# Chunked gated linear-attention block followed by a quantized feed-forward layer

A Trainium2 kernel in raw Bass, and a series of changes to it. Each change is traced through the code, then its result is given.

The kernel walks the sequence in 128-row chunks. Every engine queue runs the same `slot(b, c)` schedule of `POS` positions, in which the feed-forward units trail the attention part by `LAG` chunks. For each chunk, Vector builds gate exponents in `ex`, Scalar turns them into `fac` with one Exp, Pool and Vector scale and update the recurrent `state`, and the tensor queue fills the PSUM banks. In rows of `nrm`, `ex` and `fac` the head columns are ordered by parity `e` and then by `r`, except that in the kernel below row 2 of `ex` and `fac` holds the heads of parity `e` in columns 0:PR of partition half `e`; `state` keeps parity `e` on partition half `e`. No automatic scheduling is used: counted semaphores such as `fac_ready`, `hint_ready` and `st_a` order the queues, and startup constants are counted on `c_dve`, `c_gcopy` and `c_wg`.

## The inputs

The reference program's inputs, by name, type and shape:

~~~text
x: float32 [8, 1024, 512]
ctx_1024: float32 [8, 1024, 512]
L0_xattn_igate_w: float32 [8, 1536]
L0_xattn_igate_b: float32 [8]
L0_xattn_fgate_w: float32 [8, 1536]
L0_xattn_fgate_b: float32 [8]
L0_xattn_ln_scale: float32 [512]
L0_ffn_ln_gamma: float32 [512]
L0_ffn_ln_beta: float32 [512]
L0_ffn_fc1_q: int32 [512, 2048]
L0_ffn_fc1_scales: float32 [4, 2048]
L0_ffn_fc1_bias: float32 [2048]
L0_ffn_fc2_q: int32 [2048, 512]
L0_ffn_fc2_scales: float32 [16, 512]
L0_ffn_fc2_bias: float32 [512]
~~~

## The kernel

This version passes the check below. Parts that the changes do not touch are left out, as marked.

~~~python
from contextlib import ExitStack
import concourse.bass as bass
from concourse import mybir
P = 128
ALU = mybir.AluOpType
ACT = mybir.ActivationFunctionType
F32 = mybir.dt.float32
F32R = mybir.dt.float32r
I32 = mybir.dt.int32
LN_EPS = 1e-5
NORM_EPS = 1e-6
NEG = -1e30
ATANH = [0.33333130962, 0.20014333164, 0.13950958323, 0.14223834211]
LAG = 5
def build(nc, x, ctx, igate_w, igate_b, fgate_w, fgate_b, ln_scale, gamma, beta,
          q1, s1, b1, q2, s2, b2, out):
    B, S, D = x.shape
    NH = igate_w.shape[0]
    DH = D // NH
    PR = NH // 2
    KT = D // P
    F = q1.shape[1]
    NJ = F // P
    CB = S // P
    NG = B * CB
    HC = 4
    R = HC * P
    NU = NJ * NG // HC
    UB = NJ * CB // HC
    UPS = NJ // HC
    POS = 4 * UPS
    VW = DH + 1
# ... lines 33 to 36 left out
    resid = nc.dram_tensor("resid_scratch", [NG * P, D], F32, kind="Internal").ap()
    with ExitStack() as es:
        def sb(name, shape, dt=F32):
            return es.enter_context(nc.sbuf_tensor(name, shape, dt))
        def pb(name):
            return es.enter_context(nc.psum_tensor(name, [P, 512], F32))
        def sem(name):
            return es.enter_context(nc.semaphore(name))
# ... lines 45 to 131 left out
        def wait(eng, semaphore, value):
            if not isinstance(value, int) or value > 0:
                eng.wait_ge(semaphore, value)
        def count7(b, c):
            return (CB - 1) * (b + c // CB) + min(c % CB + 1, CB - 1)
        def chunk_in(b, c):
            return not isinstance(b, int) or 0 <= CB * b + c < NG
        def unit_in(b, u):
            return not isinstance(b, int) or 0 <= UB * b + u < NU
        def slots(eng, slot):
            for c in range(CB - 1):
                slot(0, c)
            with eng.Fori(1, B) as b:
                for c in range(-1, CB - 1):
                    slot(b, c)
            for c in range(-1, LAG + 1):
                slot(B, c)
        def rows(eng, b, c):
            row = (CB * b + c) * P
            return bass.ds(row if isinstance(row, int) else eng.snap(row), P)
        def hv(t2d, e, w=DH):
            return t2d.rearrange("p (r e d) -> p r e d", e=2, d=w)[:, :, e, :]
        w1_pieces = [(kt, slice(nb * 512, nb * 512 + 512)) for nb in range(F // 512) for kt in range(KT)]
        assert len(w1_pieces) == NJ
        def piece_at(b, c, pos, first):
            i = (POS * c + pos - first) // 4
            return isinstance(b, int) and b == 0 and (pos - first) % 4 == 0 and 0 <= i < NJ, i
        @block.sync
        def _(sp):
# ... lines 161 to 166 left out
            for gb, c0 in ((igate_b, 0), (fgate_b, NH)):
                sp.dma_start(gbraw[:, c0:c0 + NH],
                             gb.rearrange("(o h) -> o h", o=1).broadcast_to([P, NH])).then_inc(l_const, 16)
            sp.dma_start(s1raw, s1.rearrange("k (j p) -> (k j) p", p=P)).then_inc(l_s1c, 16)
            for g in range(2):
                sp.dma_start(xin[:, g, :], xf[rows(sp, 0, g), :]).then_inc(l_x[g], 16)
                sp.dma_start(vaug[:, g, :, 1:1 + P],
                             cf[rows(sp, 0, g), :].rearrange("p (r d) -> p r d", d=P)).then_inc(l_ctx[g], 16)
            sp.dma_start(lnsc[:, :], ln_scale.rearrange("(o d) -> o d", o=1).broadcast_to([P, D])).then_inc(l_const, 16)
            sp.dma_start(b2h[:, :], b2.rearrange("(o d) -> o d", o=1).broadcast_to([P, D])).then_inc(l_const, 16)
            sp.dma_start(gcol[:, :], gamma.rearrange("(k p) -> p k", p=P), allow_slow_non_contiguous=True).then_inc(l_bias, 16)
            sp.dma_start(bcol[:, :], beta.rearrange("(k p) -> p k", p=P), allow_slow_non_contiguous=True).then_inc(l_bias, 16)
            sp.dma_start(b1c[:, :], b1.rearrange("(k p) -> p k", p=P), allow_slow_non_contiguous=True).then_inc(l_bias, 16)
            def slot(b, c):
                g = CB * b + c
                for pos in range(POS):
                    due, i = piece_at(b, c, pos, 0)
                    if due:
                        k, cols = w1_pieces[i]
                        wait(sp, w_one, i - 1)
                        sp.dma_start(rin[:, i % 2, :].bitcast(I32), q1[k * P:(k + 1) * P, cols]).then_inc(l_q1[i % 2], 16)
                    due, i = piece_at(b, c, pos, 1)
                    if due:
                        wait(sp, w_raw, i)
                        sp.dma_start(rin[:, 2, :].bitcast(I32), q2[i * P:(i + 1) * P, :]).then_inc(l_q2, 16)
                        sp.dma_start(rin[:, 3, :], s2[i:i + 1, :].broadcast_to([P, D])).then_inc(l_s2, 16)
                    if pos == 6 and chunk_in(b, c + 1) and not (isinstance(b, int) and g == 0):
                        src = rows(sp, b, c + 1)
                        wait(sp, s["cs_psum"], g + 1)
                        sp.dma_start(vaug[:, (c + 1) % 2, :, 1:1 + P],
                                     cf[src, :].rearrange("p (r d) -> p r d", d=P)
                                     ).then_inc(l_ctx[(c + 1) % 2], 16)
                        wait(sp, s["x1_ready"], g)
                        sp.dma_start(xin[:, (c + 1) % 2, :], xf[src, :]).then_inc(l_x[(c + 1) % 2], 16)
                    if pos == 15 and chunk_in(b, c - 1):
                        dst = rows(sp, b, c - 1)
                        if c % HC == 0:
                            wait(sp, st_r, 16 * (g - HC))
                        wait(sp, s["r_ready"], g)
                        sp.dma_start(resid[dst, :], hx[:, :]).then_inc(st_r, 16)
                    if pos == 15 and c % HC == 1 and unit_in(b, UPS * (c - LAG) - NJ):
                        n = g // HC - 2 if isinstance(b, int) else 2 * b + c // HC - 2
                        for m in range(HC):
                            dst = rows(sp, b, c + m - LAG - HC)
                            wait(sp, z_free, HC * n + m + 1)
                            sp.dma_start(of[dst, :], rin[:, m, :]).then_inc(rin_left[m], 16)
                if c % HC == 0 and unit_in(b, UPS * (c + 1 - LAG) - NJ):
                    n = g // HC - 2 if isinstance(b, int) else 2 * b + c // HC - 2
                    for m in range(HC):
                        wait(sp, rin_left[m], 16 * (n + 1))
                        sp.dma_start(rin[:, m, :], resid[rows(sp, b, c + m - 2 * HC), :]).then_inc(l_rin[m], 16)
# ... lines 218 to 221 left out
        def _(pool):
# ... lines 223 to 241 left out
            def rsqrt(src, dst, ready, done, value):
                wait(pool, ready, value)
                pool.tensor_tensor(dst, src, neghalf[:, 0:src.shape[-1]], ALU.pow).then_inc(done, 1)
            rsqrt(xmv[:, 2:3], xmv[:, 3:4], s["x_eps"], s["x_rstd"], 1)
            negfill = pool.to_reg(NEG)
            def slot(b, c):
                g = CB * b + c
                for pos in range(POS):
                    u = UPS * (c - LAG) + pos // 4
                    if pos == 7 and chunk_in(b, c - 1):
                        rsqrt(omv[:, 2:4], omv[:, 4:6], s["o_eps"], s["o_rstd"], g)
                    if pos % 4 == 3 and unit_in(b, u):
                        wait(pool, part_dve, 2 * (UB * b + u) + 2)
                        pool.tensor_tensor(ybuf[:, u % 2, :], ybuf[:, u % 2, :], vhalf[:, :], ALU.add
                                           ).then_inc(v_ready, 1)
                    if pos == 3 and chunk_in(b, c - 1):
                        rsqrt(hmv[:, 2:3], hmv[:, 3:4], s["h_eps"], s["h_rstd"], g)
                    if pos == 10 and chunk_in(b, c + 1):
                        rsqrt(xmv[:, 2:3], xmv[:, 3:4], s["x_eps"], s["x_rstd"], g + 2)
                    if pos == 0 and chunk_in(b, c - 1) and c % CB > 1:
                        pool.tensor_tensor(state[:, :, :], state[:, :, :],
                                           fac[:, 2, 0:PR].unsqueeze(2).broadcast_to([P, PR, VW]), ALU.mult
                                           ).then_inc(s["st_a"], 1)
                    if pos == 2 and chunk_in(b, c - 1):
                        wait(pool, s["rec_ready"], g)
                        wait(pool, s["h_evac"], g)
                        for e in range(2):
                            last = pool.tensor_tensor(
                                hv(hx[:, :], e), hv(hx[:, :], e),
                                nrm[:, 1, e * PR:e * PR + PR].unsqueeze(2).broadcast_to([P, PR, DH]), ALU.mult)
                        last.then_inc(s["h_ready"], 1)
                    if pos % 4 == 2 and unit_in(b, u - 1):
                        wait(pool, yhi_ready, UB * b + u)
                        pool.tensor_tensor(ylo[:, (u - 1) % 4, :], ybuf[:, (u - 1) % 2, :],
                                          yhi[:, (u - 1) % 4, :].bitcast(F32), ALU.subtract).then_inc(ylo_ready, 1)
                    if pos == 12:
                        if chunk_in(b, c):
                            wait(pool, s["argA"], g + 1)
                            wait(pool, s["argB"], g + 1)
                            pool.tensor_tensor(carry[:, :], neghalf[:, 0:1], neghalf[:, 0:1], ALU.add)
                    if pos == 13 and chunk_in(b, c):
                        dm = dmat[:, :, :, :].rearrange("p e r t -> p (e r) t")
                        pool.affine_select(out=dm, in_=dm, compare_op=ALU.is_ge, fill=negfill, base=0,
                                           pattern=[[0, NH], [1, P]], channel_multiplier=-1
                                           ).then_inc(s["masked"], 1)
                        if c % CB == 0:
                            pool.memset(hint[:, :, :, :], 0.0).then_inc(s["hint_ready"], 1)
                        else:
                            wait(pool, s["hint_raw"], count7(b, c - 1))
                            wait(pool, s["fac_ready"], g + 1)
                            for e in range(2):
                                last = pool.tensor_tensor(
                                    hint[:, e, :, :], hint[:, e, :, :],
                                    fac[:, 0, e * PR:(e + 1) * PR].unsqueeze(2).broadcast_to([P, PR, VW]), ALU.mult)
                            last.then_inc(s["hint_ready"], 1)
                        if c % CB != CB - 1:
                            wait(pool, s["upd_psum"], count7(b, c - 1))
                            wait(pool, s["fac_ready"], g + 1)
# ... lines 300 to 304 left out
                    if pos == 14:
                        if chunk_in(b, c - 1):
                            wait(pool, s["r_a"], g)
                            pool.tensor_tensor(hx[:, :], hx[:, :], b2h[:, :], ALU.add).then_inc(s["r_ready"], 1)
            slots(pool, slot)
        @block.scalar
        def _(act):
# ... lines 312 to 314 left out
            act.activation(wg[:, KT:2 * KT, :].rearrange("p k h -> p (k h)"),
                           bankA[:, KT * 2 * NH:2 * KT * 2 * NH], ACT.Copy).then_inc(c_gcopy, 1)
            act.activation(s1c[:, :], bankB[:, 0:KT * NJ], ACT.Copy).then_inc(c_gcopy, 1)
            def slot(b, c):
                g = CB * b + c
                for pos in range(POS):
                    u = UPS * (c - LAG) + pos // 4
                    j = u % NJ
                    if pos % 4 == 0 and unit_in(b, u):
                        U = UB * b + u
                        wait(act, fc1_part, 4 * U + 1)
                        wait(act, ylo_ready, U - 1)
                        act.activation(ybuf[:, u % 2, :], ypsum[0][:, :], ACT.Identity, bias=b1c[:, j:j + 1],
                                       scale=s1c[:, j:j + 1]).then_inc(part_act, 1)
                    if pos % 4 == 1 and unit_in(b, u - 1):
                        U = UB * b + u - 1
# ... lines 331 to 333 left out
                    if pos % 4 == 2 and unit_in(b, u):
                        U = UB * b + u
                        wait(act, fc1_part, 4 * U + 3)
                        wait(act, v_ready, U)
                        act.activation(vhalf[:, :], ypsum[0][:, :], ACT.Copy,
                                       scale=s1c[:, 2 * NJ + j:2 * NJ + j + 1]).then_inc(part_act, 1)
                    due, i = piece_at(b, c, pos, 3)
                    if due:
# ... lines 342 to 377 left out
                    if pos == 11 and chunk_in(b, c - 1):
# ... lines 379 to 386 left out
                        if k == 0:
                            wait(act, fc1_part, 4 * NJ * (n - 1))
                        act.activation(hhi[:, n_par, :, k * P:(k + 1) * P], hstage[:, :, :], ACT.Copy
                                       ).then_inc(hhi_ready, 1)
                    if pos == 13 and chunk_in(b, c):
                        wait(act, s["ex_ready"], g + 1)
                        wait(act, s["hint_ready"], g)
                        wait(act, s["kg_ready"], count7(b, c - 1))
                        act.activation(fac[:, :, :], ex[:, :, :], ACT.Exp).then_inc(s["fac_ready"], 1)
                        wait(act, s["masked"], g + 1)
                        act.activation(dmat[:, :, :, :], dmat[:, :, :, :], ACT.Exp).then_inc(s["d_ready"], 1)
                    if pos % 4 == 2 and unit_in(b, u - 1):
                        U = UB * b + u - 1
# ... lines 400 to 405 left out
        def _(dve):
            def mean_var(src, st, mv, mvs, eps, value, scale=1.0):
                dve.bn_stats(st[:, :], src)
                dve.drain()
                dve.bn_aggr(mv[:, 0:2], st[:, :]).then_inc(mvs, 1)
                wait(dve, mvs, value)
                dve.tensor_scalar(mv[:, 2:3], mv[:, 1:2], LN_EPS, scale, ALU.add, ALU.mult).then_inc(eps, 1)
            def x_stats(b, c):
                g = CB * b + c
                wait(dve, l_x[c % 2], 16 * (4 * b + c // 2 + 1))
                mean_var(xin[:, c % 2, :], xst, xmv, s["x_mv"], s["x_eps"], g + 1, float(DH))
            def q_norm(b, c):
                g = CB * b + c
                wait(dve, s["x_rstd"], g + 1)
                wait(dve, s["qT_psum"], g)
                dve.tensor_scalar(qn[:, :], xin[:, c % 2, :], xmv[:, 0:1], xmv[:, 3:4], ALU.subtract, ALU.mult
                                  ).then_inc(s["qn_ready"], 1)
            dve.memset(ats[:, :].bitcast(F32), 0.0).then_inc(c_dve, 1)
            dve.memset(ex[:, :, :], 0.0).then_inc(c_dve, 1)
            x_stats(0, 0)
            dve.wait_ge(c_sel, 2)
            dve.tensor_copy(sel[:, :], sel32[:, :]).then_inc(c_dve, 1)
            dve.wait_ge(l_const, 64)
            for e in range(2):
                dve.tensor_copy(gbias[:, :].rearrange("p (g e r) -> p g e r", g=2, e=2)[:, :, e, :],
                                gbraw[:, :].rearrange("p (g r e) -> p g r e", g=2, e=2)[:, :, :, e]).then_inc(c_dve, 1)
            dve.tensor_scalar(b2h[:, :], b2h[:, :], 0.5, None, ALU.mult).then_inc(c_dve, 1)
            dve.wait_ge(c_gcopy, 3)
            dve.tensor_tensor(wg[:, KT:2 * KT, :].rearrange("p k h -> p (k h)"),
                              wg[:, KT:2 * KT, :].rearrange("p k h -> p (k h)"),
                              bankA[:, 2 * KT * 2 * NH:3 * KT * 2 * NH], ALU.add).then_inc(c_wg, 1)
            q_norm(0, 0)
            def log1p(value):
                e, zinv, z, z2, acc = gtmp[:, 1, :], ser[:, 0, :], ser[:, 1, :], ser[:, 2, :], ser[:, 3, :]
                wait(dve, s["e_ready"], value)
                dve.tensor_scalar(zinv, e, 2.0, None, ALU.add)
                dve.drain()
                dve.reciprocal(z2, zinv)
                dve.drain()
                dve.tensor_tensor(z, e, z2, ALU.mult)
                dve.drain()
                dve.tensor_tensor(z2, z, z, ALU.mult)
                dve.drain()
                dve.tensor_scalar(acc, z2, ATANH[-1], None, ALU.mult)
                for k in reversed(ATANH[:-1]):
                    dve.drain()
                    dve.scalar_tensor_tensor(out=acc, in0=acc, scalar=k, in1=z2, op0=ALU.add, op1=ALU.mult)
                dve.drain()
                dve.scalar_tensor_tensor(out=acc, in0=acc, scalar=1.0, in1=z, op0=ALU.add, op1=ALU.mult)
                dve.drain()
                dve.scalar_tensor_tensor(out=lf[:, :], in0=acc, scalar=-2.0, in1=gtmp[:, 0, :], op0=ALU.mult,
                                         op1=ALU.add).then_inc(s["lf_ready"], 1)
            def h_of_chunk(v):
                banks = [bank[:, 0:PR * VW].rearrange("p (r w) -> p r w", w=VW) for bank in (bankA, bankB)]
                heads = [slice(e * PR, e * PR + PR) for e in range(2)]
                wait(dve, s["hint_ready"], v)
                wait(dve, s["h_psum"], v)
                for e in range(2):
                    last = dve.tensor_tensor(nrm[:, 1, heads[e]], banks[e][:, :, e * DH], hint[:, e, :, e * DH], ALU.add)
                last.then_inc(s["sum_ready"], 1)
                wait(dve, st_r, 16 * (v - 1))
                for e in range(2):
                    last = dve.tensor_tensor(hv(hx[:, :], e), banks[e][:, :, 1 - e:1 - e + DH],
                                             hint[:, e, :, 1 - e:1 - e + DH], ALU.add)
                last.then_inc(s["h_evac"], 1)
                wait(dve, s["sum_ready"], v)
                dve.scalar_tensor_tensor(out=nrm[:, 0, :], in0=nrm[:, 1, :], scalar=-1.0, in1=fac[:, 3, :],
                                         op0=ALU.mult, op1=ALU.max).then_inc(s["nrm_a"], 1)
                wait(dve, s["nrm_a"], v)
                dve.tensor_tensor(nrm[:, 0, :], nrm[:, 0, :], nrm[:, 1, :], ALU.max).then_inc(s["nrm_b"], 1)
                wait(dve, s["nrm_b"], v)
                dve.tensor_scalar(nrm[:, 0, :], nrm[:, 0, :], NORM_EPS, None, ALU.add).then_inc(s["nrm_c"], 1)
                wait(dve, s["nrm_c"], v)
                dve.reciprocal(nrm[:, 1, :], nrm[:, 0, :]).then_inc(s["rec_ready"], 1)
            def update_state(b, c):
                sf = state[:, :, :].rearrange("p r w -> p (r w)")
                if (c - 1) % CB == 0:
                    wait(dve, s["upd_psum"], count7(b, c - 1))
                    dve.tensor_copy(sf, bankB[:, 0:PR * VW]).then_inc(s["state_ready"], 1)
                    return
                wait(dve, s["st_a"], (CB - 2) * (b + (c - 1) // CB) + (c - 1) % CB)
                wait(dve, s["upd_psum"], count7(b, c - 1))
                dve.tensor_tensor(sf, sf, bankB[:, 0:PR * VW], ALU.add).then_inc(s["state_ready"], 1)
            def exponents(b, c):
                g, first = CB * b + c, c % CB == 0
                wait(dve, s["abc_psum"], g + 1)
                for e, (bank, done) in enumerate(((bankA, s["argA"]), (bankB, s["argB"]))):
                    bv = bank[:, :].rearrange("p (r t) -> p r t", t=P)
                    hs = slice(e * PR, e * PR + PR)
                    dve.tensor_copy(mnew[:, c % 2, hs], bv[:, :, P - 1])
                    dve.tensor_tensor(dmat[:, e, :, :], acol[:, hs].unsqueeze(2).broadcast_to([P, PR, P]),
                                      bv, ALU.subtract).then_inc(done, 1)
                mprev = minit[:, :] if first else mnew[:, (c + 1) % 2, :]
                wait(dve, s["argB"], g + 1)
                wait(dve, s["an_ready"], g + 1)
                dve.tensor_tensor(ex[:, 0, :], mprev, an[:, :], ALU.subtract)
                dve.tensor_tensor(ex[:, 1, :], acol[:, :], mnew[:, c % 2, :], ALU.subtract)
                for e in range(2):
                    ps, hs = slice(e * DH, e * DH + DH), slice(e * PR, e * PR + PR)
                    dve.tensor_tensor(ex[ps, 2, 0:PR], mprev[ps, hs], mnew[ps, c % 2, hs], ALU.subtract)
                dve.scalar_tensor_tensor(out=ex[:, 3, :], in0=cs[:, :], scalar=-1.0, in1=an[:, :],
                                         op0=ALU.mult, op1=ALU.subtract).then_inc(s["ex_ready"], 1)
            def slot(b, c):
                g = CB * b + c
                first = c % CB == 0
                for pos in range(POS):
                    u = UPS * (c - LAG) + pos // 4
                    j = u % NJ
                    if pos % 4 == 1 and unit_in(b, u):
                        U = UB * b + u
                        wait(dve, fc1_part, 4 * U + 2)
                        wait(dve, part_act, 2 * U + 1)
                        dve.scalar_tensor_tensor(out=ybuf[:, u % 2, :], in0=ypsum[1][:, :],
                                                 scalar=s1c[:, NJ + j:NJ + j + 1], in1=ybuf[:, u % 2, :],
                                                 op0=ALU.mult, op1=ALU.add).then_inc(part_dve, 1)
                    if pos in (3, 11, 15) and unit_in(b, u):
                        U = UB * b + u
                        wait(dve, fc1_part, 4 * U + 4)
                        wait(dve, part_act, 2 * U + 2)
                        dve.scalar_tensor_tensor(out=vhalf[:, :], in0=ypsum[1][:, :],
                                                 scalar=s1c[:, 3 * NJ + j:3 * NJ + j + 1], in1=vhalf[:, :],
                                                 op0=ALU.mult, op1=ALU.add).then_inc(part_dve, 1)
                    due, i = piece_at(b, c, pos, 4)
                    if due:
                        wait(dve, l_q2, 16 * (i + 1))
                        wait(dve, l_s2, 16 * (i + 1))
                        wait(dve, w_hi, i - 1)
                        dve.scalar_tensor_tensor(out=ybuf[:, i % 2, :], in0=rin[:, 2, :].bitcast(I32), scalar=-128.0,
                                                 in1=rin[:, 3, :], op0=ALU.add, op1=ALU.mult).then_inc(w_raw, 1)
                    due, i = piece_at(b, c, pos, 6)
                    if due:
                        wait(dve, w_hi, i + 1)
                        dve.tensor_tensor(w2l[:, i, :], ybuf[:, i % 2, :], w2h[:, i, :].bitcast(F32), ALU.subtract
                                          ).then_inc(w_lo, 1)
                        if i == NJ - 1:
                            for m in range(HC):
                                dve.drain().then_inc(rin_left[m], 16)
                    if pos == 2 and chunk_in(b, c - 1):
                        h_of_chunk(g)
                    if pos == 3 and chunk_in(b, c - 1) and c % CB != 0:
                        update_state(b, c)
                    if pos == 3 and chunk_in(b, c - 1):
                        wait(dve, s["h_ready"], g)
                        mean_var(hx[:, :], hst, hmv, s["h_mv"], s["h_eps"], g)
                    if pos == 3 and chunk_in(b, c):
                        wait(dve, s["gate_psum"], g + 1)
                        dve.tensor_tensor(gate[:, :], bankA[:, 0:2 * NH], gbias[:, :], ALU.add
                                          ).then_inc(s["gate_ready"], 1)
                        wait(dve, s["gate_ready"], g + 1)
                        dve.scalar_tensor_tensor(out=ser[:, 0, :], in0=gate[:, NH:2 * NH], scalar=-1.0,
                                                 in1=gate[:, NH:2 * NH], op0=ALU.mult, op1=ALU.max
                                                 ).then_inc(s["absf"], 1)
                        dve.tensor_scalar(gtmp[:, 0, :], gate[:, NH:2 * NH], 0.0, None, ALU.min)
                    if pos == 4 and chunk_in(b, c):
                        log1p(g + 1)
                    if pos == 5 and chunk_in(b, c - 1):
                        dve.scalar_tensor_tensor(out=hx[:, :], in0=hx[:, :], scalar=hmv[:, 0:1], in1=lnsc[:, :],
                                                 op0=ALU.subtract, op1=ALU.mult).then_inc(s["hs_ready"], 1)
                        wait(dve, s["hs_ready"], g)
                        wait(dve, s["h_rstd"], g)
                        dve.scalar_tensor_tensor(out=hx[:, :], in0=hx[:, :], scalar=hmv[:, 3:4],
                                                 in1=xin[:, (c - 1) % 2, :], op0=ALU.mult, op1=ALU.add
                                                 ).then_inc(s["x1_ready"], 1)
                    if pos == 6 and chunk_in(b, c):
                        wait(dve, s["cs_psum"], g + 1)
                        dve.tensor_copy(cs[:, :], bankA[:, 0:NH])
                        dve.tensor_tensor(acol[:, :], gate[:, 0:NH], bankA[:, 0:NH], ALU.subtract
                                          ).then_inc(s["a_ready"], 1)
                        if first:
                            dve.tensor_copy(lfsum[:, :], lf[:, :]).then_inc(s["lfsum_ready"], 1)
                        else:
                            dve.tensor_tensor(lfsum[:, :], lfsum[:, :], lf[:, :], ALU.add
                                              ).then_inc(s["lfsum_ready"], 1)
                    if pos == 6 and unit_in(b, u):
                        U = UB * b + u
                        wait(dve, fc1_part, 4 * U + 4)
                        wait(dve, part_act, 2 * U + 2)
                        dve.scalar_tensor_tensor(out=vhalf[:, :], in0=ypsum[1][:, :],
                                                 scalar=s1c[:, 3 * NJ + j:3 * NJ + j + 1], in1=vhalf[:, :],
                                                 op0=ALU.mult, op1=ALU.add).then_inc(part_dve, 1)
                    if pos == 6 and chunk_in(b, c - 1):
                        wait(dve, s["x1_ready"], g)
                        dve.bn_stats(ost[:, :], hx[:, :])
                        dve.drain()
                        dve.bn_aggr(omv[:, 0:2], ost[:, :]).then_inc(s["o_mv"], 1)
                        wait(dve, s["o_mv"], g)
                        dve.tensor_scalar(omv[:, 2:3], omv[:, 1:2], LN_EPS, None, ALU.add)
                        dve.tensor_scalar(omv[:, 3:4], omv[:, 1:2], 1.0 + LN_EPS, LN_EPS ** 2, ALU.mult, ALU.add
                                          ).then_inc(s["o_eps"], 1)
                    if pos == 7 and chunk_in(b, c - 1):
                        wait(dve, s["o_rstd"], g)
                        dve.tensor_scalar(omv[:, 6:7], omv[:, 4:5], 1.0, None, ALU.add)
                        dve.tensor_scalar(omv[:, 7:8], omv[:, 0:1], omv[:, 4:5], -1.0, ALU.mult, ALU.mult
                                          ).then_inc(s["r_coef"], 1)
                        wait(dve, s["hT_psum"], g - 1)
                        dve.tensor_scalar(hn[:, :], hx[:, :], omv[:, 0:1], omv[:, 5:6], ALU.subtract, ALU.mult
                                          ).then_inc(s["hn_ready"], 1)
                    if pos == 8 and chunk_in(b, c):
                        wait(dve, s["aT_psum"], g + 1)
                        init = NEG if first else at[:, (c + 1) % 2, P - 1:P]
                        dve.tensor_tensor_scan(at[:, c % 2, :], bankB[0:NH, 0:P],
                                               minit[0:NH, 0:1].broadcast_to([NH, P]), init, ALU.max,
                                               ALU.max).then_inc(s["at_ready"], 1)
                        wait(dve, s["at_ready"], g + 1)
                        dve.tensor_copy(ats[0:NH, :], at[:, c % 2, :]).then_inc(s["ahi_ready"], 1)
                        wait(dve, s["ahi_ready"], g + 1)
                        dve.tensor_tensor(ats[32:32 + NH, :], at[:, c % 2, :], ats[0:NH, :].bitcast(F32),
                                          ALU.subtract).then_inc(s["ats_ready"], 1)
                    if pos == 10 and chunk_in(b, c):
                        wait(dve, s["an_psum"], g + 1)
# ... lines 616 to 622 left out
                    if pos % 4 == 1 and unit_in(b, u - 1):
                        wait(dve, pre_ready, UB * b + u)
                        dve.scalar_tensor_tensor(out=ybuf[:, (u - 1) % 2, :], in0=tbuf[:, :], scalar=1.0,
                                                 in1=ybuf[:, (u - 1) % 2, :], op0=ALU.add, op1=ALU.mult
                                                 ).then_inc(y_ready, 1)
                    if pos == 13 and chunk_in(b, c - 1):
                        k, n_par = (c - 1) % HC, (c - 1) // HC % 2
                        wait(dve, hhi_ready, g)
                        dve.tensor_tensor(hlo[:, n_par, :, k * P:(k + 1) * P], hstage[:, :, :],
                                          hhi[:, n_par, :, k * P:(k + 1) * P].bitcast(F32), ALU.subtract
                                          ).then_inc(hlo_ready, 1)
                    if pos == 14 and chunk_in(b, c):
                        wait(dve, s["d_ready"], g + 1)
                        wait(dve, s["score_psum"], g + 1)
                        for e, (bank, done) in enumerate(((bankA, s["pA"]), (bankB, s["pB"]))):
                            dv = dmat[:, e, :, :].rearrange("p r t -> p (r t)")
                            dve.tensor_tensor(dv, dv, bank[:, :], ALU.mult).then_inc(done, 1)
                    if 9 <= pos < 9 + HC and c % HC == 1 and unit_in(b, UPS * (c - LAG) - NJ):
                        n = 2 * b + c // HC - 2
                        for m in (pos - 9,):
                            wait(dve, l_rin[m], 16 * (n + 1))
                            wait(dve, fc2_part, HC * (NJ * (n + 1) - 1) + m + 1)
                            dve.scalar_tensor_tensor(out=rin[:, m, :], in0=zpsum[m][:, :], scalar=0.25,
                                                     in1=rin[:, m, :], op0=ALU.mult, op1=ALU.add
                                                     ).then_inc(z_free, 1)
            slots(dve, slot)
        @block.tensor
        def _(pe):
            pe.wait_ge(c_ident, 1)
            pe.wait_ge(l_gw, 12 * 16)
            for k in range(3 * KT):
                last = pe.transpose(bankA[:, k * 2 * NH:(k + 1) * 2 * NH], gwraw[k // KT][:, k % KT * P:(k % KT + 1) * P],
                                    ident[0:2 * NH, 0:2 * NH])
            pe.wait_ge(l_s1c, 16)
            pe.transpose(bankB[:, 0:KT * NJ], s1raw, ident[0:KT * NJ, 0:KT * NJ]).then_inc(c_gwT, 1)
            pe.wait_ge(c_ready, 6)
            pe.wait_ge(c_dve, 6)
            pe.wait_ge(c_gcopy, 3)
            pe.wait_ge(c_wg, 1)
            def fc1(b, u, k):
                U, j, n = UB * b + u, u % NJ, 2 * b + u // NJ
                wait(pe, part_act if k % 2 == 0 else part_dve, 2 * U + k // 2)
                if j == 0 and k == 0:
                    if isinstance(U, int) and U == 0:
                        pe.wait_ge(w_one, NJ)
                    wait(pe, hhi_ready, HC * (n + 1))
                    wait(pe, hlo_ready, HC * (n + 1))
                for ht in (hhi, hlo):
                    last = pe.matmul(ypsum[k % 2][:, :], w1[:, k, j * P:(j + 1) * P], ht[:, u // NJ % 2, k, :],
                                     start=ht is hhi, stop=ht is hlo)
                last.then_inc(fc1_part, 1)
            def fc2(b, u, m):
                U, j, n = UB * b + u, u % NJ, 2 * b + u // NJ
                if m == 0:
                    if isinstance(U, int) and U == 0:
# ... lines 678 to 680 left out
                if j == 0:
                    wait(pe, z_free, HC * (n - 1) + m + 1)
                ms = slice(m * P, (m + 1) * P)
                for t, (yt, wt) in enumerate(((yhi, w2h), (yhi, w2l), (ylo, w2h))):
                    last = pe.matmul(zpsum[m][:, :], yt[:, u % 4, ms], wt[:, j, :],
                                     start=(j == 0 and t == 0), stop=(j == NJ - 1 and t == 2))
                last.then_inc(fc2_part, 1)
            def slot(b, c):
# ... lines 689 to 691 left out
                for pos in range(POS):
# ... lines 693 to 720 left out
                    if pos == 3 and back and c % CB != 0:
                        wait(pe, s["h_evac"], g)
                        wait(pe, s["kg_ready"], count7(b, c - 1))
                        for pr in range(PR):
# ... lines 725 to 731 left out
                    if pos == 3 and front:
                        wait(pe, s["h_evac"], g)
                        wait(pe, s["qT_ready"], g + 1)
                        wait(pe, s["kT_ready"], g + 1)
# ... lines 736 to 793 left out
_INS = ['x', 'ctx_1024', 'L0_xattn_igate_w', 'L0_xattn_igate_b', 'L0_xattn_fgate_w', 'L0_xattn_fgate_b',
        'L0_xattn_ln_scale', 'L0_ffn_ln_gamma', 'L0_ffn_ln_beta', 'L0_ffn_fc1_q', 'L0_ffn_fc1_scales',
        'L0_ffn_fc1_bias', 'L0_ffn_fc2_q', 'L0_ffn_fc2_scales', 'L0_ffn_fc2_bias']
def kernel(**inputs):
# ... lines 798 to 803 left out
    for name in _INS:
        a = _np.ascontiguousarray(inputs[name])
        arrays[f"in_{name}_dram"] = a
        args.append(nc.dram_tensor(f"in_{name}_dram", a.shape, _mybir.dt.from_np(a.dtype), kind="ExternalInput").ap())
    shape = tuple(inputs['x'].shape)
    args.append(nc.dram_tensor("out_0_dram", shape, F32, kind="ExternalOutput").ap())
# ... lines 810 to 813 left out
~~~

## The check

Each version is built for the chip and then run in the instruction-level simulator with its race detector on. The run must end, and the outputs must be finite and agree with the reference within bounds. A version can fail by a data race (a PSUM bank conflict among them), a semaphore race, a deadlock, NaN or inf, wrong values, a read of memory that it has not written, or a refusal by the build. The simulator fills memory that was never written with NaN and refuses most reads of bytes that still belong to an earlier tile.

## Change 1, to the kernel above

~~~diff
--- before.py
+++ after.py
@@ -258,18 +258,6 @@
                         rsqrt(hmv[:, 2:3], hmv[:, 3:4], s["h_eps"], s["h_rstd"], g)
                     if pos == 10 and chunk_in(b, c + 1):
                         rsqrt(xmv[:, 2:3], xmv[:, 3:4], s["x_eps"], s["x_rstd"], g + 2)
-                    if pos == 0 and chunk_in(b, c - 1) and c % CB > 1:
-                        pool.tensor_tensor(state[:, :, :], state[:, :, :],
-                                           fac[:, 2, 0:PR].unsqueeze(2).broadcast_to([P, PR, VW]), ALU.mult
-                                           ).then_inc(s["st_a"], 1)
-                    if pos == 2 and chunk_in(b, c - 1):
-                        wait(pool, s["rec_ready"], g)
-                        wait(pool, s["h_evac"], g)
-                        for e in range(2):
-                            last = pool.tensor_tensor(
-                                hv(hx[:, :], e), hv(hx[:, :], e),
-                                nrm[:, 1, e * PR:e * PR + PR].unsqueeze(2).broadcast_to([P, PR, DH]), ALU.mult)
-                        last.then_inc(s["h_ready"], 1)
                     if pos % 4 == 2 and unit_in(b, u - 1):
                         wait(pool, yhi_ready, UB * b + u)
                         pool.tensor_tensor(ylo[:, (u - 1) % 4, :], ybuf[:, (u - 1) % 2, :],
@@ -421,7 +409,6 @@
                 dve.tensor_scalar(qn[:, :], xin[:, c % 2, :], xmv[:, 0:1], xmv[:, 3:4], ALU.subtract, ALU.mult
                                   ).then_inc(s["qn_ready"], 1)
             dve.memset(ats[:, :].bitcast(F32), 0.0).then_inc(c_dve, 1)
-            dve.memset(ex[:, :, :], 0.0).then_inc(c_dve, 1)
             x_stats(0, 0)
             dve.wait_ge(c_sel, 2)
             dve.tensor_copy(sel[:, :], sel32[:, :]).then_inc(c_dve, 1)
@@ -477,12 +464,25 @@
                 dve.tensor_scalar(nrm[:, 0, :], nrm[:, 0, :], NORM_EPS, None, ALU.add).then_inc(s["nrm_c"], 1)
                 wait(dve, s["nrm_c"], v)
                 dve.reciprocal(nrm[:, 1, :], nrm[:, 0, :]).then_inc(s["rec_ready"], 1)
+                wait(dve, s["rec_ready"], v)
+                wait(dve, s["h_evac"], v)
+                for e in range(2):
+                    last = dve.tensor_tensor(hv(hx[:, :], e), hv(hx[:, :], e),
+                                             nrm[:, 1, heads[e]].unsqueeze(2).broadcast_to([P, PR, DH]), ALU.mult)
+                last.then_inc(s["h_ready"], 1)
+                wait(dve, s["h_ready"], v)
             def update_state(b, c):
                 sf = state[:, :, :].rearrange("p r w -> p (r w)")
                 if (c - 1) % CB == 0:
                     wait(dve, s["upd_psum"], count7(b, c - 1))
                     dve.tensor_copy(sf, bankB[:, 0:PR * VW]).then_inc(s["state_ready"], 1)
                     return
+                for e in range(2):
+                    ps = slice(e * DH, e * DH + DH)
+                    last = dve.tensor_tensor(
+                        state[ps, :, :], state[ps, :, :],
+                        fac[ps, 2, e * PR:e * PR + PR].unsqueeze(2).broadcast_to([DH, PR, VW]), ALU.mult)
+                last.then_inc(s["st_a"], 1)
                 wait(dve, s["st_a"], (CB - 2) * (b + (c - 1) // CB) + (c - 1) % CB)
                 wait(dve, s["upd_psum"], count7(b, c - 1))
                 dve.tensor_tensor(sf, sf, bankB[:, 0:PR * VW], ALU.add).then_inc(s["state_ready"], 1)
@@ -500,9 +500,7 @@
                 wait(dve, s["an_ready"], g + 1)
                 dve.tensor_tensor(ex[:, 0, :], mprev, an[:, :], ALU.subtract)
                 dve.tensor_tensor(ex[:, 1, :], acol[:, :], mnew[:, c % 2, :], ALU.subtract)
-                for e in range(2):
-                    ps, hs = slice(e * DH, e * DH + DH), slice(e * PR, e * PR + PR)
-                    dve.tensor_tensor(ex[ps, 2, 0:PR], mprev[ps, hs], mnew[ps, c % 2, hs], ALU.subtract)
+                dve.tensor_tensor(ex[:, 2, :], mprev, mnew[:, c % 2, :], ALU.subtract)
                 dve.scalar_tensor_tensor(out=ex[:, 3, :], in0=cs[:, :], scalar=-1.0, in1=an[:, :],
                                          op0=ALU.mult, op1=ALU.subtract).then_inc(s["ex_ready"], 1)
             def slot(b, c):
@@ -518,7 +516,7 @@
                         dve.scalar_tensor_tensor(out=ybuf[:, u % 2, :], in0=ypsum[1][:, :],
                                                  scalar=s1c[:, NJ + j:NJ + j + 1], in1=ybuf[:, u % 2, :],
                                                  op0=ALU.mult, op1=ALU.add).then_inc(part_dve, 1)
-                    if pos in (3, 11, 15) and unit_in(b, u):
+                    if pos % 4 == 3 and unit_in(b, u):
                         U = UB * b + u
                         wait(dve, fc1_part, 4 * U + 4)
                         wait(dve, part_act, 2 * U + 2)
@@ -545,7 +543,6 @@
                     if pos == 3 and chunk_in(b, c - 1) and c % CB != 0:
                         update_state(b, c)
                     if pos == 3 and chunk_in(b, c - 1):
-                        wait(dve, s["h_ready"], g)
                         mean_var(hx[:, :], hst, hmv, s["h_mv"], s["h_eps"], g)
                     if pos == 3 and chunk_in(b, c):
                         wait(dve, s["gate_psum"], g + 1)
@@ -576,13 +573,6 @@
                         else:
                             dve.tensor_tensor(lfsum[:, :], lfsum[:, :], lf[:, :], ALU.add
                                               ).then_inc(s["lfsum_ready"], 1)
-                    if pos == 6 and unit_in(b, u):
-                        U = UB * b + u
-                        wait(dve, fc1_part, 4 * U + 4)
-                        wait(dve, part_act, 2 * U + 2)
-                        dve.scalar_tensor_tensor(out=vhalf[:, :], in0=ypsum[1][:, :],
-                                                 scalar=s1c[:, 3 * NJ + j:3 * NJ + j + 1], in1=vhalf[:, :],
-                                                 op0=ALU.mult, op1=ALU.add).then_inc(part_dve, 1)
                     if pos == 6 and chunk_in(b, c - 1):
                         wait(dve, s["x1_ready"], g)
                         dve.bn_stats(ost[:, :], hx[:, :])
@@ -656,7 +646,7 @@
             pe.wait_ge(l_s1c, 16)
             pe.transpose(bankB[:, 0:KT * NJ], s1raw, ident[0:KT * NJ, 0:KT * NJ]).then_inc(c_gwT, 1)
             pe.wait_ge(c_ready, 6)
-            pe.wait_ge(c_dve, 6)
+            pe.wait_ge(c_dve, 5)
             pe.wait_ge(c_gcopy, 3)
             pe.wait_ge(c_wg, 1)
             def fc1(b, u, k):
~~~

The change moves the `state` decay and the `hx` normalizer multiply from the Pool queue to the Vector queue, writes `ex[:, 2, :]` for all heads, drops the `ex` memset, and regroups the `vhalf` updates. Two things are to be checked: whether the moved `state` multiply runs after `fac` is ready and earlier `state` readers are done, and whether each partition half reads its own heads' `fac` columns.

`update_state` runs at `pos == 3`, behind `wait(dve, s["hint_ready"], v)` in `h_of_chunk(g)`, with v = g. The multiply is reached only when (c - 1) % CB is not 0. For such a chunk Pool signals `hint_ready` after `wait(pool, s["hint_raw"], count7(b, c - 1))` and `wait(pool, s["fac_ready"], g + 1)`. Pool's old multiply stood behind these same waits, so `fac` is ready and the `state` readers are as finished as before.

Vector's previous `state` add is cut off by `dve.drain()` in `mean_var`. The halves start in quadrants 0 and 2, so by the VectorE page of the Trainium skill the second is held until the first finishes, and its `st_a` covers both. CB - 2 increments per batch match the wait.

`ex[:, 2, :]` now holds head e*PR + r in that column on every partition. Half `e` multiplies by `fac[ps, 2, e * PR:e * PR + PR]`, its own heads. All four `ex` rows are written over all columns, and five `c_dve` increments meet the wait of five. The `hx` multiply keeps both of its waits, and `wait(dve, s["h_ready"], v)` after it replaces the one removed before `mean_var`. The `vhalf` update of position 6 moves to position 7 with the same `u` and the same two waits.

Verdict: it passes the check.

Result: the version passed the check.

## Change 2, to the kernel above

~~~diff
--- before.py
+++ after.py
@@ -656,7 +656,7 @@
             pe.wait_ge(l_s1c, 16)
             pe.transpose(bankB[:, 0:KT * NJ], s1raw, ident[0:KT * NJ, 0:KT * NJ]).then_inc(c_gwT, 1)
             pe.wait_ge(c_ready, 6)
-            pe.wait_ge(c_dve, 6)
+            pe.wait_ge(c_dve, 5)
             pe.wait_ge(c_gcopy, 3)
             pe.wait_ge(c_wg, 1)
             def fc1(b, u, k):
~~~

The change lowers the tensor queue's startup wait on `c_dve` from six to five and leaves all of the increments in place. Two things are to be checked: whether the first five `c_dve` increments cover every Vector write that the tensor queue relies on, and whether the halving of `b2h` is still ordered before the Pool add that reads `b2h`.

The `c_dve` increments stand on the Vector queue in this order: the `ats` memset, the `ex` memset, the `sel` copy, two `gbias` copies, and the halving of `b2h`. The PSUM page of the Trainium skill states that Vector's queue is strict FIFO, so a count of five stands for `ats`, `ex`, `sel` and both `gbias` halves. Of the six, only the in-place `b2h` write falls outside. The tensor queue then also executes `pe.wait_ge(c_wg, 1)`, and that increment belongs to the `wg` addition, which follows all six in the same FIFO. Six increments against a wait of five leave nothing parked.

`b2h` is read by Pool at `pos == 14` in `pool.tensor_tensor(hx[:, :], hx[:, :], b2h[:, :], ALU.add)`, under `chunk_in(b, c - 1)`. Under the same condition at `pos == 3`, Pool's `rsqrt` has waited for `h_eps` to reach g. Vector raises `h_eps` in `mean_var` after a `dve.drain()` that comes later than the halving, and a drain waits until the engine is idle. That chain does not pass through the tensor queue's wait.

Verdict: it passes the check.

Result: the version passed the check.

## Change 3, on top of change 2

~~~diff
--- before.py
+++ after.py
@@ -259,9 +259,12 @@
                     if pos == 10 and chunk_in(b, c + 1):
                         rsqrt(xmv[:, 2:3], xmv[:, 3:4], s["x_eps"], s["x_rstd"], g + 2)
                     if pos == 0 and chunk_in(b, c - 1) and c % CB > 1:
-                        pool.tensor_tensor(state[:, :, :], state[:, :, :],
-                                           fac[:, 2, 0:PR].unsqueeze(2).broadcast_to([P, PR, VW]), ALU.mult
-                                           ).then_inc(s["st_a"], 1)
+                        for e in range(2):
+                            ps = slice(e * DH, e * DH + DH)
+                            last = pool.tensor_tensor(
+                                state[ps, :, :], state[ps, :, :],
+                                fac[ps, 2, e * PR:e * PR + PR].unsqueeze(2).broadcast_to([DH, PR, VW]), ALU.mult)
+                        last.then_inc(s["st_a"], 1)
                     if pos == 2 and chunk_in(b, c - 1):
                         wait(pool, s["rec_ready"], g)
                         wait(pool, s["h_evac"], g)
@@ -421,7 +424,6 @@
                 dve.tensor_scalar(qn[:, :], xin[:, c % 2, :], xmv[:, 0:1], xmv[:, 3:4], ALU.subtract, ALU.mult
                                   ).then_inc(s["qn_ready"], 1)
             dve.memset(ats[:, :].bitcast(F32), 0.0).then_inc(c_dve, 1)
-            dve.memset(ex[:, :, :], 0.0).then_inc(c_dve, 1)
             x_stats(0, 0)
             dve.wait_ge(c_sel, 2)
             dve.tensor_copy(sel[:, :], sel32[:, :]).then_inc(c_dve, 1)
~~~

The change splits the Pool decay multiply of `state` into two partition halves, each with its own `fac` column range, and removes the startup memset of `ex`. Two things are to be checked: whether every `ex` element that the Exp into `fac` reads has been written, and whether the `fac` columns that each half reads hold the decays of that half's heads.

`exponents` writes rows 0, 1 and 3 of `ex` over all head columns. Row 2 is written by `dve.tensor_tensor(ex[ps, 2, 0:PR], mprev[ps, hs], mnew[ps, c % 2, hs], ALU.subtract)`, so both halves fill columns 0:PR. A 512-wide bank split with `t=P` holds four heads, so PR is 4 and NH is 8. Columns 4 to 7 of row 2 were filled by `dve.memset(ex[:, :, :], 0.0)`, which is deleted.

Five `c_dve` increments remain and meet `pe.wait_ge(c_dve, 5)`, so startup goes on. In slot 0 at `pos == 13`, Scalar passes its `ex_ready` wait and issues `act.activation(fac[:, :, :], ex[:, :, :], ACT.Exp)`. It reads 4 x 8 elements on each partition, four of them never written.

The lower half multiplies by `fac` columns 0:4, its own decays. The upper half takes columns 4:8, while its heads' decays lie in columns 0:4. That second fault would also harm a chip, but it needs `c % CB > 1`, so slot 2; the Exp in slot 0 reads unwritten memory first.

Verdict: it reads memory that it has not written, or goes out of bounds.

Result: the version read memory that it had not written, or went out of bounds.

~~~text
RuntimeError: Attempt to read data for sbuf tensor ex (id: 63) accessed memory that's partially uninitialized
~~~
